# Kernel start-up: latent loading, normalisation and turning shared out differently between the queues and engines

A Trainium2 kernel in raw Bass, reviewed for correctness before it was run.

## The reference

~~~python
import numpy as np
import jax
import jax.numpy as jnp
def _softmax(x, axis=-1):
    return jax.nn.softmax(x, axis=axis)
def _gelu(x):
    return jax.nn.gelu(x, approximate=True)
def _silu(x):
    return jax.nn.silu(x)
def _sigmoid(x):
    return jax.nn.sigmoid(x)
def _layernorm(x, axis=-1, eps=1e-05):
    m = jnp.mean(x, axis=axis, keepdims=True)
    v = jnp.var(x, axis=axis, keepdims=True)
    return (x - m) / jnp.sqrt(v + eps)
def _scatter_add(tgt, idx, src, axis=0):
    return tgt.at[idx].add(src)
def _segment_sum(src, seg, n):
    return jax.ops.segment_sum(src, seg, n)
kernel_name = 'mk_perceiver_d1_seqx_r4_7f30c4'
def setup_inputs(seed: int=0):
    np.random.seed(seed)
    _w = jnp.asarray
    def _rec_inputs():
        import jax
        import jax.numpy as jnp
        _rk = jax.random.key(seed)
        x = -0.0005207 + 1.001 * jax.random.normal(jax.random.fold_in(_rk, 1), (16, 64, 256), jnp.float32)
        _lenS = 64 - jax.random.randint(jax.random.fold_in(_rk, 7), (16,), 0, max(1, 64 // 4) + 1, jnp.int32)
        _lenS2 = 1024 - jax.random.randint(jax.random.fold_in(_rk, 8), (16,), 0, max(1, 1024 // 4) + 1, jnp.int32)
        _ctx_1024P = jax.random.normal(jax.random.fold_in(_rk, 11), (16, 16, 256), jnp.float32)
        _ctx_1024c = jax.random.dirichlet(jax.random.fold_in(_rk, 511), 0.3 * jnp.ones((16,), jnp.float32), (16, 1024))
        _ctx_1024t = jnp.einsum('bsk,bkd->bsd', _ctx_1024c, _ctx_1024P)
        _ctx_1024t = _ctx_1024t * jax.lax.rsqrt(jnp.mean(jnp.square(_ctx_1024t)) + 1e-12) * 0.953939
        ctx_1024 = -1.52775e-05 + 0.999936 * (_ctx_1024t + 0.3 * jax.random.normal(jax.random.fold_in(_rk, 611), (16, 1024, 256), jnp.float32))
        return (x, ctx_1024)
    x, ctx_1024 = _rec_inputs()
    def _L0_xattn_setup():
        import jax, jax.numpy as jnp
        import numpy as np
        DIM = 256
        HEADS = 16
        DHEAD = 64
        INNER = HEADS * DHEAD
        EPS = 1e-05
        def layer_norm(x, g, b):
            mu = jnp.mean(x, axis=-1, keepdims=True)
            var = jnp.mean(jnp.square(x - mu), axis=-1, keepdims=True)
            return (x - mu) * jax.lax.rsqrt(var + EPS) * g + b
        def apply_rope(x, cos, sin):
            d2 = x.shape[-1] // 2
            x1, x2 = (x[..., :d2], x[..., d2:])
            return jnp.concatenate([x1 * cos - x2 * sin, x2 * cos + x1 * sin], axis=-1)
        key = jax.random.key(seed)
        ks = jax.random.split(key, 10)
        B, N, S = (8, 64, 1024)
        latents = jax.random.normal(ks[0], (B, N, DIM), dtype=jnp.float32)
        context = jax.random.normal(ks[1], (B, S, DIM), dtype=jnp.float32)
        cos = jax.random.uniform(ks[2], (S, DHEAD // 2), dtype=jnp.float32)
        sin = jax.random.uniform(ks[3], (S, DHEAD // 2), dtype=jnp.float32)
        init = lambda k, shp, fan_in: jax.random.normal(k, shp, dtype=jnp.float32) / np.sqrt(fan_in)
        return {'latents': latents, 'context': context, 'cos': cos, 'sin': sin, 'ln_lat_g': jnp.ones((DIM,), jnp.float32), 'ln_lat_b': jnp.zeros((DIM,), jnp.float32), 'ln_ctx_g': jnp.ones((DIM,), jnp.float32), 'ln_ctx_b': jnp.zeros((DIM,), jnp.float32), 'Wq': init(ks[4], (DIM, INNER), DIM), 'Wkv': init(ks[5], (DIM, 2 * INNER), DIM), 'Wo': init(ks[6], (INNER, DIM), INNER), 'bo': jnp.zeros((DIM,), jnp.float32)}
    _L0_xattn_all = _L0_xattn_setup()
    _L0_xattn_in = {k: v for k, v in _L0_xattn_all.items() if k in ('cos', 'sin', 'ln_lat_g', 'ln_lat_b', 'ln_ctx_g', 'ln_ctx_b', 'Wq', 'Wkv', 'Wo', 'bo')}
    del _L0_xattn_all
    def _L0_attn_setup():
        import jax, jax.numpy as jnp
        import numpy as np
        B, T, C = (2, 512, 256)
        H, M = (16, 64)
        D = C // H
        key = jax.random.key(seed)
        ks = jax.random.split(key, 6)
        x = jax.random.normal(ks[0], (B, T, C), dtype=jnp.float32)
        Wqkv = jax.random.normal(ks[1], (3 * C, C), dtype=jnp.float32) / np.sqrt(C)
        bqkv = jax.random.normal(ks[2], (3 * C,), dtype=jnp.float32) * 0.02
        Wout = jax.random.normal(ks[3], (C, C), dtype=jnp.float32) / np.sqrt(C)
        bout = jax.random.normal(ks[4], (C,), dtype=jnp.float32) * 0.02
        proj = jax.random.normal(ks[5], (H, D, M), dtype=jnp.float32) / np.sqrt(D)
        return {'x': x, 'Wqkv': Wqkv, 'bqkv': bqkv, 'Wout': Wout, 'bout': bout, 'proj': proj}
    _L0_attn_all = _L0_attn_setup()
    _L0_attn_in = {k: v for k, v in _L0_attn_all.items() if k in ('Wqkv', 'bqkv', 'Wout', 'bout', 'proj')}
    del _L0_attn_all
    def _L0_ffn_setup():
        import jax, jax.numpy as jnp
        import numpy as np
        D_MODEL, D_FF, N_EXPERTS, TOP_K = (256, 1024, 8, 2)
        key = jax.random.key(seed)
        k0, k1, k2, k3 = jax.random.split(key, 4)
        x = jax.random.normal(k0, (2, 512, D_MODEL), dtype=jnp.float32)
        Wg = jax.random.normal(k1, (D_MODEL, N_EXPERTS), dtype=jnp.float32) * 0.02
        W1 = jax.random.normal(k2, (N_EXPERTS, D_MODEL, D_FF), dtype=jnp.float32) * 0.02
        b1 = jnp.zeros((N_EXPERTS, D_FF), dtype=jnp.float32)
        W2 = jax.random.normal(k3, (N_EXPERTS, D_FF, D_MODEL), dtype=jnp.float32) * 0.02
        b2 = jnp.zeros((N_EXPERTS, D_MODEL), dtype=jnp.float32)
        return {'x': x, 'Wg': Wg, 'W1': W1, 'b1': b1, 'W2': W2, 'b2': b2}
    _L0_ffn_all = _L0_ffn_setup()
    _L0_ffn_in = {k: v for k, v in _L0_ffn_all.items() if k in ('Wg', 'W1', 'b1', 'W2', 'b2')}
    del _L0_ffn_all
    return {'x': x, 'ctx_1024': ctx_1024, 'L0_xattn_cos': _L0_xattn_in['cos'], 'L0_xattn_sin': _L0_xattn_in['sin'], 'L0_xattn_ln_lat_g': _L0_xattn_in['ln_lat_g'], 'L0_xattn_ln_lat_b': _L0_xattn_in['ln_lat_b'], 'L0_xattn_ln_ctx_g': _L0_xattn_in['ln_ctx_g'], 'L0_xattn_ln_ctx_b': _L0_xattn_in['ln_ctx_b'], 'L0_xattn_Wq': _L0_xattn_in['Wq'], 'L0_xattn_Wkv': _L0_xattn_in['Wkv'], 'L0_xattn_Wo': _L0_xattn_in['Wo'], 'L0_xattn_bo': _L0_xattn_in['bo'], 'L0_attn_Wqkv': _L0_attn_in['Wqkv'], 'L0_attn_bqkv': _L0_attn_in['bqkv'], 'L0_attn_Wout': _L0_attn_in['Wout'], 'L0_attn_bout': _L0_attn_in['bout'], 'L0_attn_proj': _L0_attn_in['proj'], 'L0_ffn_Wg': _L0_ffn_in['Wg'], 'L0_ffn_W1': _L0_ffn_in['W1'], 'L0_ffn_b1': _L0_ffn_in['b1'], 'L0_ffn_W2': _L0_ffn_in['W2'], 'L0_ffn_b2': _L0_ffn_in['b2']}
def reference(x, ctx_1024, L0_xattn_cos, L0_xattn_sin, L0_xattn_ln_lat_g, L0_xattn_ln_lat_b, L0_xattn_ln_ctx_g, L0_xattn_ln_ctx_b, L0_xattn_Wq, L0_xattn_Wkv, L0_xattn_Wo, L0_xattn_bo, L0_attn_Wqkv, L0_attn_bqkv, L0_attn_Wout, L0_attn_bout, L0_attn_proj, L0_ffn_Wg, L0_ffn_W1, L0_ffn_b1, L0_ffn_W2, L0_ffn_b2):
    import jax
    import jax.numpy as jnp
    def _L0_xattn_ref(latents, context, cos, sin, ln_lat_g, ln_lat_b, ln_ctx_g, ln_ctx_b, Wq, Wkv, Wo, bo):
        import jax, jax.numpy as jnp
        import numpy as np
        DIM = 256
        HEADS = 16
        DHEAD = 64
        INNER = HEADS * DHEAD
        EPS = 1e-05
        def layer_norm(x, g, b):
            mu = jnp.mean(x, axis=-1, keepdims=True)
            var = jnp.mean(jnp.square(x - mu), axis=-1, keepdims=True)
            return (x - mu) * jax.lax.rsqrt(var + EPS) * g + b
        def apply_rope(x, cos, sin):
            d2 = x.shape[-1] // 2
            x1, x2 = (x[..., :d2], x[..., d2:])
            return jnp.concatenate([x1 * cos - x2 * sin, x2 * cos + x1 * sin], axis=-1)
        b, n, _ = latents.shape
        s = context.shape[1]
        lat = layer_norm(latents, ln_lat_g, ln_lat_b)
        ctx = layer_norm(context, ln_ctx_g, ln_ctx_b)
        q = (lat @ Wq).reshape(b, n, HEADS, DHEAD).transpose(0, 2, 1, 3)
        kv = ctx @ Wkv
        k, v = jnp.split(kv, 2, axis=-1)
        k = k.reshape(b, s, HEADS, DHEAD).transpose(0, 2, 1, 3)
        v = v.reshape(b, s, HEADS, DHEAD).transpose(0, 2, 1, 3)
        k = apply_rope(k, cos[None, None], sin[None, None])
        scale = DHEAD ** (-0.5)
        attn = jnp.einsum('bhnd,bhsd->bhns', q, k) * scale
        attn = jnp.clip(attn, -11.0, 11.0)
        attn = jax.nn.softmax(attn, axis=-1)
        out = jnp.einsum('bhns,bhsd->bhnd', attn, v)
        out = out.transpose(0, 2, 1, 3).reshape(b, n, INNER)
        return out @ Wo + bo
    def _L0_attn_ref(x, Wqkv, bqkv, Wout, bout, proj):
        import jax, jax.numpy as jnp
        import numpy as np
        B, T, C = (2, 512, 256)
        H, M = (16, 64)
        D = C // H
        b, t, c = x.shape
        h, d, m = proj.shape
        qkv = x @ Wqkv.T + bqkv
        q, k, v = jnp.split(qkv, 3, axis=-1)
        to_heads = lambda z: z.reshape(b, t, h, d).transpose(0, 2, 1, 3)
        q, k, v = (to_heads(q), to_heads(k), to_heads(v))
        qf, kf, vf = (q.astype(jnp.float32), k.astype(jnp.float32), v.astype(jnp.float32))
        pf = proj.astype(jnp.float32)
        q_prime = jax.nn.relu(jnp.einsum('bhtd,hdm->bhtm', qf, pf))
        k_prime = jax.nn.relu(jnp.einsum('bhtd,hdm->bhtm', kf, pf))
        k_cumsum = jnp.cumsum(k_prime, axis=2)
        kv_prod = jnp.einsum('bhtm,bhtd->bhtmd', k_prime, vf)
        kv_cumsum = jnp.cumsum(kv_prod, axis=2)
        context = jnp.einsum('bhtm,bhtmd->bhtd', q_prime, kv_cumsum)
        norm = jnp.einsum('bhtm,bhtm->bht', q_prime, k_cumsum)
        out = context / (norm[..., None] + 1e-06)
        out = out.astype(x.dtype).transpose(0, 2, 1, 3).reshape(b, t, c)
        return out @ Wout.T + bout
    def _L0_ffn_ref(x, Wg, W1, b1, W2, b2):
        import jax, jax.numpy as jnp
        import numpy as np
        D_MODEL, D_FF, N_EXPERTS, TOP_K = (256, 1024, 8, 2)
        B = x.shape[:-1]
        xs = x.reshape(-1, x.shape[-1])
        T = xs.shape[0]
        gate_logits = xs @ Wg
        weights, sel = jax.lax.top_k(gate_logits, TOP_K)
        weights = jax.nn.softmax(weights.astype(jnp.float32), axis=1).astype(x.dtype)
        h = jax.nn.relu(jnp.einsum('td,edf->etf', xs, W1) + b1[:, None, :])
        out_e = jnp.einsum('etf,efd->etd', h, W2) + b2[:, None, :]
        tok = jnp.arange(T)
        picked = out_e[sel, tok[:, None]]
        out = jnp.einsum('tk,tkd->td', weights, picked)
        return out.reshape(*B, x.shape[-1])
    x = x + _L0_xattn_ref(_layernorm(x, axis=-1), ctx_1024, L0_xattn_cos, L0_xattn_sin, L0_xattn_ln_lat_g, L0_xattn_ln_lat_b, L0_xattn_ln_ctx_g, L0_xattn_ln_ctx_b, L0_xattn_Wq, L0_xattn_Wkv, L0_xattn_Wo, L0_xattn_bo)
    x = x + _L0_attn_ref(_layernorm(x, axis=-1), L0_attn_Wqkv, L0_attn_bqkv, L0_attn_Wout, L0_attn_bout, L0_attn_proj)
    x = x + _L0_ffn_ref(_layernorm(x, axis=-1), L0_ffn_Wg, L0_ffn_W1, L0_ffn_b1, L0_ffn_W2, L0_ffn_b2)
    return x
_drawn_inputs = setup_inputs
def setup_inputs(seed=0):
    import zlib
    import numpy as np
    out = dict(_drawn_inputs(seed))
    spreads = {'L0_xattn_ln_lat_g': (1.0, 0.6),
     'L0_xattn_ln_lat_b': (0.0, 0.44),
     'L0_xattn_ln_ctx_g': (1.0, 0.2),
     'L0_xattn_ln_ctx_b': (0.0, 0.1),
     'L0_xattn_bo': (0.0, 0.1),
     'L0_ffn_b1': (0.0, 0.318),
     'L0_ffn_b2': (0.0, 0.1)}
    factors = {'L0_xattn_cos': 4.66, 'L0_xattn_sin': 4.359, 'L0_attn_bout': 3.288}
    for name, (base, spread) in spreads.items():
        noise = np.random.default_rng([zlib.crc32(name.encode()), seed]).standard_normal(out[name].shape)
        drawn = base * np.exp(spread * noise) if base else spread * noise
        out[name] = jnp.asarray(drawn.astype(out[name].dtype))
    for name, factor in factors.items():
        out[name] = (out[name] * factor).astype(out[name].dtype)
    return out
~~~

## The kernel before

This version passed the check below.

Parts that the change does not touch are left out, as marked.

~~~python
from contextlib import ExitStack
import numpy as np
import concourse.bass as bass
from concourse import mybir
F32 = mybir.dt.float32
F32R = mybir.dt.float32r
U32 = mybir.dt.uint32
I32 = mybir.dt.int32
ALU = mybir.AluOpType
ACT = mybir.ActivationFunctionType
P = 128
B, N, D = 16, 64, 256
S = 1024
H, DH = 16, 64
HALF = DH // 2
INNER = H * DH
KC = D // P
PAIRS = H // 2
ST = S // P
TOK = B * N
TT = TOK // P
STEPS = B * PAIRS
TILES = B * ST
EPS = 1e-5
CLIP = 11.0
SCALE = DH ** -0.5
LOW, HIGH = float(np.exp(-CLIP)), float(np.exp(CLIP))
F = 1024
FT = F // P
E = 8
TOPK = 2
ROWS = P
GROUPS = (TOPK * TOK + E * (ROWS - 1)) // ROWS
EARLY_TILES = 5
EARLY = -(-(TOPK * EARLY_TILES * P - E * (ROWS - 1)) // ROWS)
LATE = GROUPS - EARLY
GT = GROUPS + 1
AH, AD, AM = 16, 16, 64
CH = TOK // 2
APAIRS = AH // 2
WB, XB = 3, 3
def build(nc, x, ctx_1024, cos, sin, lat_g, lat_b, ctx_g, ctx_b, Wq, Wkv, Wo, bo, Wqkv, bqkv, Wout, bout, proj,
          Wg, W1, b1, W2, b2, out):
    with ExitStack() as ctx:
        def sem(name):
            return ctx.enter_context(nc.semaphore(name))
        def sb(name, shape, dt=F32, scope=ctx):
            return scope.enter_context(nc.sbuf_tensor(name, shape, dt))
# ... lines 49 to 107 left out
        p_lo = sb("p_lo", [P, 2, S], F32R, xattn)
        xl = raw[:, 1]
        qo = sb("qo", [P, PAIRS, TOK], F32, xattn)
        xattn.close()
# ... lines 112 to 181 left out
        x_slots = nc.dram_tensor("x_slots", [E * TOK + ROWS, D + 2], F32, kind="Internal").ap()
        acc = out.rearrange("b n d -> (b n) d")
        bank = ctx.enter_context(nc.psum_tensor("bank", [P, 8, 512], F32))
# ... lines 185 to 188 left out
        pr_by_head = pr[:].rearrange("p (t h n) -> p h t n", h=2, n=N)
        wq_ld, wk_ld, wv_ld, wo_ld, cs_ld, vec_ld, affine_ld = (sem(n) for n in ("wq_ld", "wk_ld", "wv_ld", "wo_ld", "cs_ld", "vec_ld", "affine_ld"))
        x_ld = [sem(f"x_ld{i}") for i in range(2)]
        ctx_ld = [sem(f"ctx_ld{i}") for i in range(2)]
        vec2_ld, wout_ld, misc_ld, b2_ld, proj_ld = (sem(n) for n in ("vec2_ld", "wout_ld", "misc_ld", "b2_ld", "proj_ld"))
# ... lines 194 to 216 left out
        ident_done, consts_done = sem("ident_done"), sem("consts_done")
        xl_bn, xl_stats, xl_var, xl_rstd, xl_norm = sem("xl_bn"), sem("xl_stats"), sem("xl_var"), sem("xl_rstd"), sem("xl_norm")
        xl_nmr_done, xl_norm_act = sem("xl_nmr_done"), sem("xl_norm_act")
        latT_ps, latT_done, latT_dve = sem("latT_ps"), sem("latT_done"), sem("latT_dve")
        wk_hi_done, wk_lo_done, scaled = sem("wk_hi_done"), sem("wk_lo_done"), sem("scaled")
        crep_done, tab_ps, tab_done = sem("crep_done"), sem("tab_ps"), sem("tab_done")
        q_ps, q_act, q_dve = sem("q_ps"), sem("q_act"), sem("q_dve")
        bn_done, stats_done, var_done, rstd_done, xhat_done = sem("bn_done"), sem("stats_done"), sem("var_done"), sem("rstd_done"), sem("xhat_done")
# ... lines 225 to 248 left out
        def lat_bank(t, k):
            return bank[:, ((7, 6, 5, 4), (0, 1, 2, 3))[k][t] if t < TT // 2 else 7 - t % 2, k * P:(k + 1) * P]
        def wq_part(whole, n):
            return whole.rearrange("p t d -> p (t d)")[:, 0:KC * INNER].rearrange("p (k n) -> p k n", k=KC)[:, :, n * 2 * P:(n + 1) * 2 * P]
        def wq_high(n):
            return wq_part(x_hi[:, 1], n)
        def wq_low(n):
            return wq_part(x_lo[:, 1], n)
        def lat_part(part, u):
            return part[:, 1, :, S // 2 + u * P:S // 2 + (u + 1) * P]
        def y_bank(t):
            return bank[:, t if t < 2 else 4, 0:D]
        def q_bank(g, c):
            return bank[:, (2, 3, 4, 2, 3, 4, 6, 7)[g] if c else g % 4, :]
        block = ctx.enter_context(nc.Block())
        @block.sync
        def _(sp):
            def ctx_rows(b):
                return ctx_1024[b].rearrange("(p t) d -> p t d", t=ST)
            sp.dma_start(cs_raw[:, 0], cos.rearrange("(p t) i -> p t i", t=ST)).then_inc(cs_ld, 16)
            sp.dma_start(cs_raw[:, 1], sin.rearrange("(p t) i -> p t i", t=ST)).then_inc(cs_ld, 16)
            for i in range(2):
                half = slice(i * TT // 2, (i + 1) * TT // 2)
                sp.dma_start(xl[:, half], x.rearrange("b n d -> (b n) d").rearrange("(t p) d -> p t d", p=P)[:, half]).then_inc(x_ld[i], 16)
            for i, v in enumerate((lat_g, lat_b)):
                sp.dma_start(vec_rows[i * KC:(i + 1) * KC, :], v.rearrange("(k p) -> k p", p=P)).then_inc(vec_ld, 16)
            kv = Wkv.rearrange("(k p) n -> p k n", p=P)
            sp.dma_start(wq_raw[:], Wq.rearrange("(k p) n -> p k n", p=P)).then_inc(wq_ld, 16)
            sp.dma_start(raw[:, 0], ctx_rows(0)).then_inc(ctx_ld[0], 16)
            sp.dma_start(ctx_scale[:], ctx_g.partition_broadcast(P)).then_inc(affine_ld, 16)
            sp.dma_start(ctx_shift[:], ctx_b.partition_broadcast(P)).then_inc(affine_ld, 16)
            sp.dma_start(wk_raw[:], kv[:, :, 0:INNER]).then_inc(wk_ld, 16)
            sp.dma_start(wv[:], kv[:, :, INNER:2 * INNER]).then_inc(wv_ld, 16)
            sp.wait_ge(latT_ps, TT)
            sp.dma_start(raw[:, 1], ctx_rows(1)).then_inc(ctx_ld[1], 16)
            sp.wait_ge(fill_done, 2)
            sp.dma_start(x_slots[E * TOK:, :], fill[:]).then_inc(fill_st, 16)
            for r in range(KC):
                for h in range(2):
                    sp.dma_start(wout_raw[:, r, h * P:(h + 1) * P].rearrange("p (g d) -> p g d", d=AD),
                                 Wout[r * P:(r + 1) * P, :].rearrange("p (g h d) -> p h g d", h=2, d=AD)[:, h]).then_inc(wout_ld, 16)
            sp.dma_start(vec_rows2[0:E * FT, :], b1.rearrange("e (f p) -> (e f) p", p=P)).then_inc(vec2_ld, 16)
            sp.dma_start(vec_rows2[E * FT:, :], bqkv[0:2 * D].rearrange("(r p) -> r p", p=P)).then_inc(vec2_ld, 16)
            sp.dma_start(wg[:], Wg.rearrange("(k p) e -> p k e", p=P)).then_inc(misc_ld, 16)
            sp.wait_ge(feat_w_zero, 1)
            for h in range(AH):
                r = h % 8 * AD
                sp.dma_start(feat_w[r:r + AD, h // 8, h % 2 * AM:(h % 2 + 1) * AM], proj[h]).then_inc(proj_ld, 16)
            def step(j):
                if there(j + 2):
                    i = j % 2
                    wait(sp, kw_done, j + 3)
                    for r in range(4):
# ... lines 302 to 313 left out
            for j in range(STEPS):
                step(j)
                if j in (STEPS - 14, STEPS - 13):
                    half = slice((j - STEPS + 14) * TT // 2, (j - STEPS + 15) * TT // 2)
                    sp.wait_ge(x_lo_done, TILES - ST)
                    sp.wait_ge(xT_ps, TILES - ST)
                    sp.dma_start(raw[:, 0, half], x.rearrange("b n d -> (b n) d").rearrange("(t p) d -> p t d", p=P)[:, half]).then_inc(x2_ld, 16)
                if j in (STEPS - 10, STEPS - 9):
                    half = slice((j - STEPS + 10) * PAIRS // 2, (j - STEPS + 11) * PAIRS // 2)
                    sp.wait_ge(k_ps, STEPS - PAIRS)
                    sp.dma_start(wo[:, half], Wo.rearrange("(g p) n -> p g n", p=P)[:, half]).then_inc(wo_ld, 16)
                if j in (STEPS - 7, STEPS - 6):
                    i = j - STEPS + 7
# ... lines 327 to 385 left out
        @block.gpsimd
        def _(pool):
            pool.memset(ident[:], 1.0).then_inc(ident_done, 1)
            pool.wait_ge(ident_done, 1)
            pool.affine_select(out=ident[:], in_=ident[:], compare_op=ALU.is_equal, fill=0.0, base=0,
                               pattern=[[-1, P]], channel_multiplier=1).then_inc(ident_done, 1)
            pool.memset(fill[:], 0.0).then_inc(fill_done, 1)
            pool.wait_ge(fill_done, 1)
            pool.iota(fill[:, D:D + 1], [[1, 1]], base=TOK, channel_multiplier=1, allow_small_or_imprecise_dtypes=True).then_inc(fill_done, 1)
            pool.wait_ge(consts_done, 1)
            pool.memset(feat_w[:], 0.0).then_inc(feat_w_zero, 1)
            pool.memset(cvec[:, 0:1], -0.5)
            pool.memset(cvec[:, 1:2], EPS)
            pool.memset(vbd[:], 0.0).then_inc(vbd_zero, 1)
            pool.wait_ge(vbd_zero, 1)
            for b in range(2):
                at = b * (AD + 1) + AD
                pool.memset(vbd[b * N:(b + 1) * N, :, :, at:at + 1], 1.0).then_inc(vbd_ones, 1)
                pool.wait_ge(vbd_ones, b + 1)
            for c in range(2):
                t = slice(c * TT // 2, (c + 1) * TT // 2)
                eps = consts[:, 3:4].to_broadcast([P, TT // 2])
                pool.wait_ge(xl_stats, (c + 1) * TT // 2)
                pool.tensor_tensor(xl_vpe[:, t], xl_mom[:, t, 1], eps, ALU.add).then_inc(xl_var, 1)
                pool.wait_ge(xl_var, 3 * c + 1)
                pool.tensor_tensor(xl_sum[:, t], xl_vpe[:, t], eps, ALU.mult).then_inc(xl_var, 1)
                pool.wait_ge(xl_var, 3 * c + 2)
                pool.tensor_tensor(xl_vpe[:, t], xl_sum[:, t], xl_mom[:, t, 1], ALU.add).then_inc(xl_var, 1)
                pool.wait_ge(xl_var, 3 * c + 3)
                pool.tensor_tensor(xl_rsd[:, t], xl_vpe[:, t], consts[:, 2:3].to_broadcast([P, TT // 2]), ALU.pow).then_inc(xl_rstd, 1)
                pool.wait_ge(xl_rstd, c + 1)
                pool.tensor_tensor(xl_sum[:, t], xl_mom[:, t, 0], xl_rsd[:, t], ALU.mult).then_inc(xl_nmr_done, 1)
                pool.wait_ge(xl_nmr_done, 2 * c + 1)
                pool.tensor_scalar(xl_nmr[:, t], xl_sum[:, t], -1.0, None, ALU.mult).then_inc(xl_nmr_done, 1)
            def step(j):
                if there(j + 1):
                    i = (j + 1) % 2
                    wait(pool, ku_done, j + 2)
                    if j > 0:
                        pool.wait_ge(clamp_done, j + 1)
                    pool.wait_ge(sw_ld[i], ((j + 1) // 2 + 1) * 64)
                    pool.tensor_tensor(kr[:, i], kr[:, i], ksw[:, i], ALU.add).then_inc(kr_done, 1)
                if there(j + 7):
                    b, t = place(j + 7)
                    wait(pool, x_hi_done, j + 8)
                    pool.tensor_tensor(x_lo[:, b, t], raw[:, b, t], x_hi[:, b, t, 0:D].bitcast(F32), ALU.subtract).then_inc(x_lo_done, 1)
                if ST <= j + 12 and there(j + 12):
                    i = (j + 12) % 2
                    wait(pool, stats_done, j + 13)
                    pool.tensor_tensor(ve[:, i:i + 1], mv[:, i, 1:2], consts[:, 3:4], ALU.add).then_inc(var_done, 1)
                    wait(pool, var_done, j + 13)
                    pool.tensor_tensor(rstd[:, i:i + 1], ve[:, i:i + 1], consts[:, 2:3], ALU.pow).then_inc(rstd_done, 1)
            def constants():
                pool.memset(square[:], 1.0).then_inc(mask_done, 1)
# ... lines 440 to 446 left out
            for c in range(2):
                t = slice(c * ST // 2, (c + 1) * ST // 2)
                pool.wait_ge(stats_done, (c + 1) * ST // 2)
                pool.wait_ge(xl_norm_act, (2, 6)[c])
                pool.tensor_tensor(xl_vpe[:, t], xl_mom[:, t, 1], consts[:, 3:4].to_broadcast([P, ST // 2]), ALU.add).then_inc(var_done, ST // 2)
                pool.wait_ge(var_done, (c + 1) * ST // 2)
                pool.tensor_tensor(xl_rsd[:, t], xl_vpe[:, t], consts[:, 2:3].to_broadcast([P, ST // 2]), ALU.pow).then_inc(rstd_done, ST // 2)
            constants()
            for j in range(-12, 0):
# ... lines 456 to 484 left out
                if 0 <= s - 1:
                    moment_scale(1, s - 1)
                if 0 <= s - 2:
                    scatter(s - 2)
                if s == 0:
                    moment_scale(0, 2)
                if s + 1 < TT:
                    output_bias(s + 1)
            def add_rows(g):
                pool.wait_ge(ys_done, g + 1)
                if g >= 1:
                    pool.wait_ge(ys_st, 16 * g)
                pool.indirect_dma_start(acc, bass.IndirectOffsetOnAxis(ap=result_no[:, g % 2:g % 2 + 1], axis=0), ys[:, g % 2], None,
                                        bounds_check=TOK - 1, oob_is_err=False, compute_op=ALU.add).then_inc(ys_st, 16)
            pool.wait_ge(acc_st, 16 * TT)
            add_rows(0)
            scatter(TT - 1)
            for g in range(1, GROUPS):
                add_rows(g)
        @block.scalar
        def _(act):
            for f, tab in enumerate((ctab, stab)):
                act.wait_ge(tab_ps, f + 1)
                act.copy(tab[:], (psK, psS)[f]).then_inc(tab_done, 1)
            act.wait_ge(vec_ps, 1)
            act.copy(vecs[:].rearrange("p v k -> p (v k)"), psZ[:, 0:2 * KC]).then_inc(vec_done, 1)
            def lat_turned(t):
                if t == 0:
                    act.wait_ge(vec_done, 1)
                act.wait_ge(latT_ps, t + 1)
                for k in range(1 if t < TT // 2 else KC):
                    last = act.activation(latT[:, k, t * P:(t + 1) * P], lat_bank(t, k), ACT.Identity,
                                          bias=vecs[:, 1, k:k + 1], scale=vecs[:, 0, k:k + 1])
                last.then_inc(latT_done, 1)
            def key_weights(k):
                act.wait_ge(wk_ld, 16)
                act.copy(wk_hi[:, k], wk_raw[:, k]).then_inc(wk_hi_done, 1)
            def step(j):
                if there(j - 3):
                    wait(act, o_ps, j - 2)
                    wait(act, o_done, j - 3)
                    act.copy(o_part[:], psO[1]).then_inc(o_half, 1)
                if there(j):
# ... lines 528 to 546 left out
                if there(j + 10):
                    b, t = place(j + 10)
                    wait(act, xT_ps, j + 11)
                    if t == 0:
                        wait(act, k_ps, j + 10 - PAIRS)
                    act.copy(ct_hi[:, b, :, t * P:(t + 1) * P], psT[:, 0:D].rearrange("p (k c) -> p k c", k=KC)).then_inc(ct_hi_done, 1)
                if j >= STEPS - 10:
                    late_turns(j)
                if there(j - 2):
                    wait(act, zt_ps, j - 1)
                    wait(act, o_ps, j - 2)
                    act.copy(zts[:], psZT[:, 0:D]).then_inc(zts_done, 1)
            def queries(g, c):
                act.wait_ge(q_ps, PAIRS * c + g + 1)
                act.copy(qo[:, g, c * 512:(c + 1) * 512], q_bank(g, c)).then_inc(q_act, 1)
            def latents_high(u):
                act.wait_ge(latT_done, TT // 2 + u + 1)
                act.copy(lat_part(ct_hi, u), latT[:, :, (TT // 2 + u) * P:(TT // 2 + u + 1) * P]).then_inc(part_hi_done, 1)
            def latents_normalised(t):
                act.wait_ge(xl_nmr_done, 2 * (t // (TT // 2)) + 2)
                act.activation(xl[:, t], xl[:, t], ACT.Identity, bias=xl_nmr[:, t:t + 1], scale=xl_rsd[:, t:t + 1]).then_inc(xl_norm_act, 1)
            latents_normalised(2)
            latents_normalised(3)
            for t in range(TT // 2):
                lat_turned(t)
            for t in range(TT // 2, TT):
                latents_normalised(t)
            act.wait_ge(wq_ld, 16)
            for n in range(PAIRS // 2):
                act.copy(wq_high(n), wq_raw[:, :, n * 2 * P:(n + 1) * 2 * P]).then_inc(part_hi_done, 1)
            key_weights(0)
            key_weights(1)
            for g in range(PAIRS):
                queries(g, 0)
                if g >= 1:
                    step(g - 11)
                if g < TT // 2:
                    lat_turned(TT // 2 + g)
                if 0 <= g - 3 < TT // 2:
                    latents_high(g - 3)
            queries(0, 1)
            step(-3)
            queries(2, 1)
# ... lines 590 to 692 left out
                if EARLY < g < GROUPS - 2:
                    second_high(g)
        @block.vector
        def _(dve):
            for c, v in ((2, -0.5), (3, EPS)):
                dve.memset(consts[:, c:c + 1], v)
            dve.memset(x_hi[:, 0, :, D:D + 2].bitcast(F32), 1.0)
            dve.memset(rz[:], 0.0).then_inc(consts_done, 1)
            dve.wait_ge(cs_ld, 32)
            for f in range(2):
                for r in range(4):
                    o = crep[:, f, :, r * HALF:(r + 1) * HALF]
                    last = dve.tensor_scalar(o, cs_raw[:, f], -1.0 if f == 1 and r % 2 == 1 else 1.0, None, ALU.mult)
            last.then_inc(crep_done, 1)
            for t in range(TT):
                if t % (TT // 2) == 0:
                    dve.wait_ge(x_ld[t // (TT // 2)], 16)
                dve.bn_stats(xl_st6[:, t], xl[:, t]).then_inc(xl_bn, 1)
                dve.wait_ge(xl_bn, t + 1)
                dve.bn_aggr(xl_mom[:, t], xl_st6[:, t]).then_inc(xl_stats, 1)
            dve.wait_ge(xl_rstd, 1)
            for t in range(2):
                dve.tensor_scalar(xl[:, t], xl[:, t], xl_mom[:, t, 0:1], xl_rsd[:, t:t + 1], ALU.subtract, ALU.mult).then_inc(xl_norm, 1)
            dve.wait_ge(vec_done, 1)
            for u in range(TT // 2):
                dve.wait_ge(latT_ps, u + 1)
                dve.tensor_scalar(latT[:, 1, u * P:(u + 1) * P], lat_bank(u, 1), vecs[:, 0, 1:2], vecs[:, 1, 1:2], ALU.mult, ALU.add).then_inc(latT_dve, 1)
            def key_weights(k):
                dve.wait_ge(wk_ld, 16)
                dve.wait_ge(wk_hi_done, k + 1)
                dve.tensor_tensor(wk_lo[:, k], wk_raw[:, k], wk_hi[:, k].bitcast(F32), ALU.subtract).then_inc(wk_lo_done, 1)
            def outputs(j):
                if there(j):
                    col = j // PAIRS * N
                    wait(dve, o_half, j + 1)
                    dve.tensor_tensor(qo[:, j % PAIRS, col:col + N], psO[0], o_part[:], ALU.add).then_inc(o_done, 1)
            def moments_of(n):
                return (xl_mom[:, n, 0:1], xl_rsd[:, n:n + 1]) if n < ST else (mv[:, n % 2, 0:1], rstd[:, n % 2:n % 2 + 1])
            def queries(b):
                dve.tensor_copy(qs[:, b % 2], qo[:, :, b * N:(b + 1) * N]).then_inc(qs_done, 1)
            def centred(j):
                if there(j + 11):
                    b, t = place(j + 11)
                    wait(dve, rstd_done, j + 12)
                    dve.scalar_tensor_tensor(out=raw[:, b, t], in0=raw[:, b, t], scalar=moments_of(j + 11)[0], in1=ctx_scale[:],
                                             op0=ALU.subtract, op1=ALU.mult).then_inc(scaled, 1)
            def clamped(j):
                if there(j):
                    wait(dve, exp_done, j + 1)
                    dve.tensor_scalar(pr[:], pr[:], LOW, HIGH, ALU.max, ALU.min).then_inc(clamp_done, 1)
            def shifted(j):
                if there(j + 11):
                    b, t = place(j + 11)
                    wait(dve, scaled, j + 12)
                    dve.scalar_tensor_tensor(out=raw[:, b, t], in0=raw[:, b, t], scalar=moments_of(j + 11)[1], in1=ctx_shift[:],
                                             op0=ALU.mult, op1=ALU.add).then_inc(xhat_done, 1)
            def counted(j):
                if ST <= j + 12 and there(j + 12):
# ... lines 751 to 754 left out
            def sines(j):
                if there(j + 2):
                    i = j % 2
                    wait(dve, k_ps, j + 3)
                    wait(dve, s_ps, j + 1)
                    dve.tensor_tensor(kw[:, i], psK, stab[:], ALU.mult).then_inc(kw_done, 1)
            def moments_taken(j):
                if ST <= j + 12 and there(j + 12):
# ... lines 763 to 765 left out
            def cosines(j):
                if there(j + 2):
                    i = j % 2
                    dve.tensor_tensor(kr[:, i], psK, ctab[:], ALU.mult).then_inc(ku_done, 1)
            def context_low(j):
                if there(j + 10):
                    b, t = place(j + 10)
                    cols = slice(t * P, (t + 1) * P)
                    wait(dve, ct_hi_done, j + 11)
                    dve.tensor_tensor(ct_lo[:, b, :, cols], psT[:, 0:D].rearrange("p (k c) -> p k c", k=KC),
# ... lines 776 to 814 left out
            for t in range(ST):
# ... lines 816 to 818 left out
                dve.wait_ge(bn_done, t + 1)
                dve.bn_aggr(xl_mom[:, t], xl_st6[:, t]).then_inc(stats_done, 1)
            dve.wait_ge(affine_ld, 32)
            step(-11)
# ... lines 823 to 844 left out
            query_weights_low(2)
            dve.wait_ge(tab_done, 2)
            step(-2)
            half_queries(3)
# ... lines 849 to 859 left out
            def normalise(c, t):
# ... lines 861 to 864 left out
                to = xn_all[:, 0, t, 0:D] if c else xn[:, t % 2]
                dve.tensor_scalar(to, raw[:, 0, t], mom[:, c, t, 0:1], rsd[:, c, t:t + 1], ALU.subtract, ALU.mult).then_inc(xn_done[c], 1)
            def projected(t):
                dve.wait_ge(y_ps, t + 1)
# ... lines 869 to 871 left out
            def values(t):
# ... lines 873 to 876 left out
                for b in range(2):
                    rows, at = slice(b * N, (b + 1) * N), b * (AD + 1)
                    last = dve.tensor_tensor(vbd[rows, t % 2, :, at:at + AD], bank[rows, 6, 0:D].rearrange("p (h d) -> p h d", h=AH),
                                             v_bias[rows, :].rearrange("p (h d) -> p h d", h=AH), ALU.add)
                last.then_inc(v_done, 1)
            def masked(t):
                dve.wait_ge(am_ps, t + 1)
                for h in range(2):
                    dve.tensor_tensor(am[:, t % 2, h], bank[:, h].rearrange("p (g c) -> p g c", g=APAIRS),
                                      mask[:].unsqueeze(1).to_broadcast([P, APAIRS, N]), ALU.mult).then_inc(am_done, 1)
            def result(t):
                i = t % 2
# ... lines 889 to 896 left out
                dve.tensor_tensor(att[:, i].rearrange("p b (g d) -> p g b d", g=APAIRS), cv[:, :, :, 0:AD],
                                  rec[:, i, 1].unsqueeze(3).to_broadcast([P, APAIRS, 2, AD]), ALU.mult).then_inc(att_done, 1)
            def residual(t):
                dve.wait_ge(w_ps, t + 1)
# ... lines 901 to 923 left out
            def gates(t):
# ... lines 925 to 928 left out
                dve.wait_ge(gate_done, 2 * t + 2)
                dve.tensor_tensor(xn_all[:, 1, t, D + 1:D + 2], gate[:, 1, t:t + 1], xn_all[:, 0, t, D + 1:D + 2], ALU.mult).then_inc(row_done, 1)
            def slots(t):
                gates(t)
                dve.wait_ge(rank_ps, t + 1)
                dve.tensor_tensor(of_slot[:, t], bank[:, 7, 0:E], slot_0[:], ALU.add).then_inc(slot_step, 1)
                dve.wait_ge(slot_step, 3 * t + 1)
                dve.tensor_tensor(slot_of[:, t], pick[:, :, t], of_slot[:, t].unsqueeze(1).to_broadcast([P, TOPK, E]), ALU.mult).then_inc(slot_step, 1)
                dve.wait_ge(slot_step, 3 * t + 2)
                dve.tensor_reduce(slot_f[:, :, t], slot_of[:, t], mybir.AxisListType.X, ALU.add).then_inc(slot_step, 1)
# ... lines 939 to 972 left out
            def group_experts(rows_of, thresholds, op, first, n, done, early=None):
                k = TOK // ROWS
                ranks = iota[:, 0:n].unsqueeze(2).to_broadcast([P, n, E])
                dve.tensor_tensor(n_over[:], rows_of.unsqueeze(2).to_broadcast([P, E, k]), thresholds[:].unsqueeze(1).to_broadcast([P, E, k]),
                                  op).then_inc(count_done, 1)
                dve.wait_ge(count_done, done + 1)
                dve.tensor_reduce(n_exp[:, 0], n_over[:], mybir.AxisListType.X, ALU.add).then_inc(count_done, 1)
                dve.wait_ge(count_done, done + 2)
                if early is not None:
                    dve.tensor_tensor(n_exp[:, 0], n_exp[:, 0], early, ALU.add).then_inc(count_done, 1)
                    done += 1
                    dve.wait_ge(count_done, done + 2)
                dve.tensor_tensor(n_upto[:], n_exp[:, 0].unsqueeze(1).to_broadcast([P, E, E]), upto[:], ALU.mult).then_inc(count_done, 1)
                dve.wait_ge(count_done, done + 3)
                dve.tensor_reduce(n_exp[:, 1], n_upto[:], mybir.AxisListType.X, ALU.add).then_inc(count_done, 1)
                dve.wait_ge(count_done, done + 4)
                dve.tensor_tensor(group_cmp[:, 0:n], ranks, n_exp[:, 1].unsqueeze(1).to_broadcast([P, n, E]), ALU.is_ge).then_inc(count_done, 1)
                dve.tensor_tensor(n_exp[:, 2], n_exp[:, 1], n_exp[:, 0], ALU.subtract).then_inc(count_done, 1)
                dve.wait_ge(count_done, done + 5)
# ... lines 992 to 994 left out
            def group_rows(first, n, done, early=None):
                ranks = iota[:, 0:n].unsqueeze(2).to_broadcast([P, n, E])
                dve.tensor_tensor(group_in[:, 0:n], ranks, n_exp[:, 2].unsqueeze(1).to_broadcast([P, n, E]), ALU.is_ge).then_inc(count_done, 1)
                dve.wait_ge(count_done, done + 1)
                dve.tensor_tensor(group_in[:, 0:n], group_in[:, 0:n], group_cmp[:, 0:n], ALU.subtract).then_inc(count_done, 1)
                if early is not None:
                    dve.tensor_tensor(n_exp[:, 2], n_exp[:, 2], early, ALU.add).then_inc(count_done, 1)
                    done += 1
                    dve.wait_ge(count_done, done + 2)
                dve.scalar_tensor_tensor(out=n_exp[:, 3], in0=n_exp[:, 2], scalar=-float(ROWS), in1=slot_0[:], op0=ALU.mult, op1=ALU.add).then_inc(count_done, 1)
                dve.tensor_scalar(group_r[:, 0:n], iota[:, 0:n], float(ROWS), 1.0 - E * TOK, ALU.mult, ALU.add).then_inc(count_done, 1)
                dve.wait_ge(count_done, done + 4)
                dve.tensor_tensor(group_v[:, 0:n], group_r[:, 0:n].unsqueeze(2).to_broadcast([P, n, E]),
                                  n_exp[:, 3].unsqueeze(1).to_broadcast([P, n, E]), ALU.add).then_inc(count_done, 1)
                dve.wait_ge(count_done, done + 5)
                dve.tensor_tensor(group_v[:, 0:n], group_v[:, 0:n], group_in[:, 0:n], ALU.mult).then_inc(count_done, 1)
                dve.wait_ge(count_done, done + 6)
                dve.tensor_reduce(group_r[:, 0:n], group_v[:, 0:n], mybir.AxisListType.X, ALU.add).then_inc(count_done, 1)
# ... lines 1013 to 1054 left out
            def second_bias(g):
                if g == 0:
                    dve.wait_ge(b2_ld, 16)
                e = expert_of(dve, g)
                dve.tensor_scalar(gb2[:, g % 2], b2_all[:, bass.ds(e, 1)].rearrange("p o d -> p (o d)"), xs[:, g % XB, D + 1:D + 2], None, ALU.mult).then_inc(gb2_done, 1)
            def weighted_rows(g):
                dve.wait_ge(gb2_done, g + 1)
                dve.wait_ge(e_ps, g + 1)
                dve.scalar_tensor_tensor(out=ys[:, g % 2], in0=bank[:, 4, 0:D], scalar=xs[:, g % XB, D + 1:D + 2], in1=gb2[:, g % 2],
                                         op0=ALU.mult, op1=ALU.add).then_inc(ys_done, 1)
            result(TT - 1)
            gating(TT - 2)
# ... lines 1067 to 1086 left out
            def split(g, c):
# ... lines 1088 to 1092 left out
                n = 2 * (g - EARLY) + c + 1
                half = slice(c * FT // 2 * ROWS, (c + 1) * FT // 2 * ROWS)
                h = raw[:, 1, g % 2 * 4 + 2 * c:g % 2 * 4 + 2 * c + 2].rearrange("p t d -> p (t d)")
                dve.tensor_copy(h_hi[:, g % 2, half], h).then_inc(h_split, 1)
                dve.wait_ge(h_split, 2 * n - 1)
                dve.tensor_tensor(h_lo[g % 2][:, half], h, h_hi[:, g % 2, half].bitcast(F32), ALU.subtract).then_inc(h_split, 1)
            def second_low(g):
                e = expert_of(dve, g)
# ... lines 1101 to 1125 left out
            split(GROUPS - 2, 1)
            second_bias(GROUPS - 2)
            second_low(GROUPS - 1)
            numbers_of(GROUPS - 2)
            weighted_rows(GROUPS - 2)
            split(GROUPS - 1, 0)
            split(GROUPS - 1, 1)
            second_bias(GROUPS - 1)
            numbers_of(GROUPS - 1)
            weighted_rows(GROUPS - 1)
        @block.tensor
        def _(pe):
            pe.wait_ge(ident_done, 2)
            pe.wait_ge(crep_done, 1)
            for f in range(2):
                for t in range(ST):
                    last = pe.transpose((psK, psS)[f][:, t * P:(t + 1) * P], crep[:, f, t], ident[:])
                last.then_inc(tab_ps, 1)
            pe.wait_ge(vec_ld, 32)
            pe.transpose(psZ[:, 0:2 * KC], vec_rows[:], ident[0:2 * KC, 0:2 * KC]).then_inc(vec_ps, 1)
            def turn_lat(t):
                if t < 2:
                    pe.wait_ge(xl_norm, t + 1)
                else:
                    pe.wait_ge(xl_norm_act, t - 1)
                if t == 0:
                    pe.wait_ge(tab_done, 2)
                    pe.wait_ge(vec_done, 1)
                if t >= TT // 2:
                    pe.wait_ge(latT_done, (1, 2, 5, 6)[t - TT // 2])
                for k in range(KC):
                    last = pe.transpose(lat_bank(t, k), xl[:, t, k * P:(k + 1) * P], ident[:])
                last.then_inc(latT_ps, 1)
            def step(j):
                if there(j):
                    b, g = place(j)
                    wait(pe, kr_done, j + 1)
                    wait(pe, exp_done, j)
                    if g == 0:
                        pe.wait_ge(qs_done, j // PAIRS + 1)
                    for t in range(ST):
                        for c in range(2):
                            at = t * P + c * N
                            for h in range(2):
                                rows = slice(h * DH, (h + 1) * DH)
                                last = pe.matmul(heads[c * N:(c + 1) * N, h, t], kr[rows, j % 2, at:at + N], qs[rows, b, g], start=True, stop=True)
                    last.then_inc(s_ps, 1)
                if j in (STEPS - 2, STEPS - 1):
                    project_heads(j - STEPS + 2, 0, PAIRS)
                if there(j + 2):
                    b, g = place(j + 2)
                    w = slice(g * P, (g + 1) * P)
                    wait(pe, ku_done, j + 2)
                    if g == 0:
                        wait(pe, ct_lo_done, j + 2 + PAIRS)
                    for c in range(2):
                        cols = slice(c * 512, (c + 1) * 512)
                        parts = [(l, r, k) for k in range(KC) for l, r in ((wk_hi, ct_hi), (wk_hi, ct_lo), (wk_lo, ct_hi))]
                        for m, (l, r, k) in enumerate(parts):
# ... lines 1185 to 1209 left out
                if there(j - 1):
# ... lines 1211 to 1216 left out
                    for t in range(ST):
                        c = slice(t * P, (t + 1) * P)
                        pe.matmul(psZ[:, 0:D + 2], p_hi[:, i, c], x_hi[:, b, t], start=(t == 0), stop=False, skip_group_check=True)
                        pe.matmul(psZ[:, 0:D], p_hi[:, i, c], x_lo[:, b, t], start=False, stop=False, skip_group_check=True)
                        last = pe.matmul(psZ[:, 0:D + 2], p_lo[:, i, c], x_hi[:, b, t], start=False, stop=(t == ST - 1), skip_group_check=True)
                    last.then_inc(z_ps, 1)
                if there(j - 2):
# ... lines 1224 to 1226 left out
                    for k in range(KC):
                        for r in range(2):
                            rows = slice(r * DH, (r + 1) * DH)
                            for h in range(2):
                                last = pe.matmul(psO[r][h * DH:(h + 1) * DH], wv[rows, k, g * P + h * DH:g * P + (h + 1) * DH],
                                                 zts[rows, k * P + h * N:k * P + (h + 1) * N], start=(k == 0), stop=(k == KC - 1))
                    last.then_inc(o_ps, 1)
            def queries(g, c):
                if g == 0:
                    pe.wait_ge(latT_done, (c + 1) * TT // 2)
                    if c == 0:
                        pe.wait_ge(latT_dve, TT // 2)
                        pe.wait_ge(tab_done, 2)
                        pe.wait_ge(wq_ld, 16)
                if c == 0 and g >= 4:
                    pe.wait_ge(q_act, g - 3)
# ... lines 1243 to 1250 left out
                else:
                    pe.wait_ge(part_lo_done, (5, 5, 6, 6, 7, 7, 8, 8)[g])
                    lat_hi, lat_lo = ct_hi[:, 1, :, S // 2:S], ct_lo[:, 1, :, S // 2:S]
                    w = slice(g % 2 * P, (g % 2 + 1) * P)
                    parts = [(l, r, k) for k in range(KC) for l, r in ((wq_high(g // 2), lat_hi), (wq_high(g // 2), lat_lo), (wq_low(g // 2), lat_hi))]
                    for m, (l, r, k) in enumerate(parts):
# ... lines 1257 to 1530 left out
_INS = ['x', 'ctx_1024', 'L0_xattn_cos', 'L0_xattn_sin', 'L0_xattn_ln_lat_g', 'L0_xattn_ln_lat_b', 'L0_xattn_ln_ctx_g',
        'L0_xattn_ln_ctx_b', 'L0_xattn_Wq', 'L0_xattn_Wkv', 'L0_xattn_Wo', 'L0_xattn_bo', 'L0_attn_Wqkv', 'L0_attn_bqkv',
        'L0_attn_Wout', 'L0_attn_bout', 'L0_attn_proj', 'L0_ffn_Wg', 'L0_ffn_W1', 'L0_ffn_b1', 'L0_ffn_W2', 'L0_ffn_b2']
_OUTS = [((16, 64, 256), 'float32')]
def kernel(**inputs):
# ... lines 1536 to 1541 left out
    for name in _INS:
        a = _np.ascontiguousarray(inputs[name])
        arrays[f"in_{name}_dram"] = a
        args.append(nc.dram_tensor(f"in_{name}_dram", a.shape, _mybir.dt.from_np(a.dtype), kind="ExternalInput").ap())
    for i, (shape, dtype) in enumerate(_OUTS):
        dt = _mybir.dt.from_np(_np.dtype(dtype))
        args.append(nc.dram_tensor(f"out_{i}_dram", shape, dt, kind="ExternalOutput").ap())
# ... lines 1549 to 1553 left out
~~~

## The change

The change shortens the path from the first load to the first latent transposes. The first half of `x` is loaded from the scalar engine's queue, and the key weights wait behind the query weights. GpSimd computes the variance term with one fused `tensor_scalar` in place of two `tensor_tensor` instructions. The vector engine normalises latent tile 2 as well as 0 and 1, and the tensor engine waits for each table or vector copy only at the first transpose that needs its bank again.

~~~diff
--- before.py
+++ after.py
@@ -266,18 +266,17 @@
             def ctx_rows(b):
                 return ctx_1024[b].rearrange("(p t) d -> p t d", t=ST)
             sp.dma_start(cs_raw[:, 0], cos.rearrange("(p t) i -> p t i", t=ST)).then_inc(cs_ld, 16)
             sp.dma_start(cs_raw[:, 1], sin.rearrange("(p t) i -> p t i", t=ST)).then_inc(cs_ld, 16)
-            for i in range(2):
-                half = slice(i * TT // 2, (i + 1) * TT // 2)
-                sp.dma_start(xl[:, half], x.rearrange("b n d -> (b n) d").rearrange("(t p) d -> p t d", p=P)[:, half]).then_inc(x_ld[i], 16)
+            sp.dma_start(xl[:, TT // 2:TT], x.rearrange("b n d -> (b n) d").rearrange("(t p) d -> p t d", p=P)[:, TT // 2:TT]).then_inc(x_ld[1], 16)
             for i, v in enumerate((lat_g, lat_b)):
                 sp.dma_start(vec_rows[i * KC:(i + 1) * KC, :], v.rearrange("(k p) -> k p", p=P)).then_inc(vec_ld, 16)
             kv = Wkv.rearrange("(k p) n -> p k n", p=P)
             sp.dma_start(wq_raw[:], Wq.rearrange("(k p) n -> p k n", p=P)).then_inc(wq_ld, 16)
             sp.dma_start(raw[:, 0], ctx_rows(0)).then_inc(ctx_ld[0], 16)
             sp.dma_start(ctx_scale[:], ctx_g.partition_broadcast(P)).then_inc(affine_ld, 16)
             sp.dma_start(ctx_shift[:], ctx_b.partition_broadcast(P)).then_inc(affine_ld, 16)
+            sp.wait_ge(wq_ld, 16)
             sp.dma_start(wk_raw[:], kv[:, :, 0:INNER]).then_inc(wk_ld, 16)
             sp.dma_start(wv[:], kv[:, :, INNER:2 * INNER]).then_inc(wv_ld, 16)
             sp.wait_ge(latT_ps, TT)
             sp.dma_start(raw[:, 1], ctx_rows(1)).then_inc(ctx_ld[1], 16)
@@ -403,16 +402,13 @@
                 pool.memset(vbd[b * N:(b + 1) * N, :, :, at:at + 1], 1.0).then_inc(vbd_ones, 1)
                 pool.wait_ge(vbd_ones, b + 1)
             for c in range(2):
                 t = slice(c * TT // 2, (c + 1) * TT // 2)
-                eps = consts[:, 3:4].to_broadcast([P, TT // 2])
                 pool.wait_ge(xl_stats, (c + 1) * TT // 2)
-                pool.tensor_tensor(xl_vpe[:, t], xl_mom[:, t, 1], eps, ALU.add).then_inc(xl_var, 1)
-                pool.wait_ge(xl_var, 3 * c + 1)
-                pool.tensor_tensor(xl_sum[:, t], xl_vpe[:, t], eps, ALU.mult).then_inc(xl_var, 1)
-                pool.wait_ge(xl_var, 3 * c + 2)
+                pool.tensor_scalar(xl_sum[:, t], xl_mom[:, t, 1], EPS, EPS, ALU.add, ALU.mult).then_inc(xl_var, 1)
+                pool.wait_ge(xl_var, 2 * c + 1)
                 pool.tensor_tensor(xl_vpe[:, t], xl_sum[:, t], xl_mom[:, t, 1], ALU.add).then_inc(xl_var, 1)
-                pool.wait_ge(xl_var, 3 * c + 3)
+                pool.wait_ge(xl_var, 2 * c + 2)
                 pool.tensor_tensor(xl_rsd[:, t], xl_vpe[:, t], consts[:, 2:3].to_broadcast([P, TT // 2]), ALU.pow).then_inc(xl_rstd, 1)
                 pool.wait_ge(xl_rstd, c + 1)
                 pool.tensor_tensor(xl_sum[:, t], xl_mom[:, t, 0], xl_rsd[:, t], ALU.mult).then_inc(xl_nmr_done, 1)
                 pool.wait_ge(xl_nmr_done, 2 * c + 1)
@@ -502,8 +498,9 @@
             for g in range(1, GROUPS):
                 add_rows(g)
         @block.scalar
         def _(act):
+            act.dma_start(xl[:, 0:TT // 2], x.rearrange("b n d -> (b n) d").rearrange("(t p) d -> p t d", p=P)[:, 0:TT // 2]).then_inc(x_ld[0], 16)
             for f, tab in enumerate((ctab, stab)):
                 act.wait_ge(tab_ps, f + 1)
                 act.copy(tab[:], (psK, psS)[f]).then_inc(tab_done, 1)
             act.wait_ge(vec_ps, 1)
@@ -564,9 +561,8 @@
                 act.copy(lat_part(ct_hi, u), latT[:, :, (TT // 2 + u) * P:(TT // 2 + u + 1) * P]).then_inc(part_hi_done, 1)
             def latents_normalised(t):
                 act.wait_ge(xl_nmr_done, 2 * (t // (TT // 2)) + 2)
                 act.activation(xl[:, t], xl[:, t], ACT.Identity, bias=xl_nmr[:, t:t + 1], scale=xl_rsd[:, t:t + 1]).then_inc(xl_norm_act, 1)
-            latents_normalised(2)
             latents_normalised(3)
             for t in range(TT // 2):
                 lat_turned(t)
             for t in range(TT // 2, TT):
@@ -710,9 +706,9 @@
                 dve.bn_stats(xl_st6[:, t], xl[:, t]).then_inc(xl_bn, 1)
                 dve.wait_ge(xl_bn, t + 1)
                 dve.bn_aggr(xl_mom[:, t], xl_st6[:, t]).then_inc(xl_stats, 1)
             dve.wait_ge(xl_rstd, 1)
-            for t in range(2):
+            for t in range(3):
                 dve.tensor_scalar(xl[:, t], xl[:, t], xl_mom[:, t, 0:1], xl_rsd[:, t:t + 1], ALU.subtract, ALU.mult).then_inc(xl_norm, 1)
             dve.wait_ge(vec_done, 1)
             for u in range(TT // 2):
                 dve.wait_ge(latT_ps, u + 1)
@@ -1143,14 +1139,15 @@
                 last.then_inc(tab_ps, 1)
             pe.wait_ge(vec_ld, 32)
             pe.transpose(psZ[:, 0:2 * KC], vec_rows[:], ident[0:2 * KC, 0:2 * KC]).then_inc(vec_ps, 1)
             def turn_lat(t):
-                if t < 2:
+                if t < 3:
                     pe.wait_ge(xl_norm, t + 1)
                 else:
-                    pe.wait_ge(xl_norm_act, t - 1)
-                if t == 0:
-                    pe.wait_ge(tab_done, 2)
+                    pe.wait_ge(xl_norm_act, t - 2)
+                if t in (0, 2):
+                    pe.wait_ge(tab_done, t // 2 + 1)
+                if t == 3:
                     pe.wait_ge(vec_done, 1)
                 if t >= TT // 2:
                     pe.wait_ge(latT_done, (1, 2, 5, 6)[t - TT // 2])
                 for k in range(KC):
~~~

## The check

The check is the build for the chip, then a run in the instruction-level simulator with its race detector on. The run must end, and the outputs must be finite and agree with the reference within bounds. The ways it can end:

A. it passes
B. a data race: two accesses to the same memory (SBUF, PSUM or DRAM) that nothing orders, a PSUM bank conflict among them
C. a semaphore race: a wait that different increments can meet, or an increment or clear that is not ordered with a wait and can change what the wait sees
D. deadlock or hang: instructions wait on each other for ever, whether the build finds the cycle, the simulator stops, or the run times out
E. NaN or inf turns up in an output or on the way
F. wrong values: finite, but they differ from the reference by more than the check allows
G. a read of memory that was never written or still holds another tile's data, or an access out of bounds
H. the build refuses the kernel: no space, an operand or instruction that the hardware rules do not allow, or a check of the builder such as low-precision accumulation
I. the chip stops the program with an error

## The review, before the run

**Constants.** TOK = 1024, so TT = 8 and TT // 2 = 4. ST is also 8.

**Least trusted: the count of `xl_norm_act`.**
- Before, the scalar engine ran `latents_normalised(2)`, `latents_normalised(3)` and then t = 4..7. Each call does `.then_inc(xl_norm_act, 1)`, so the total was 6.
- After, tile 2 belongs to the vector engine. The scalar engine runs t = 3 and t = 4..7, so the total is 5.
- `turn_lat` was adapted: `pe.wait_ge(xl_norm_act, t - 2)` asks for 1..5 at t = 3..7, which fits.
- The semaphore has a second reader. Ahead of `constants()`, GpSimd's loop over the context statistics has `pool.wait_ge(xl_norm_act, (2, 6)[c])`. It guards the reuse of `xl_vpe` and `xl_rsd`, which the scalar engine reads as `scale`. No hunk of the diff touches it.
- At c = 0 the wait for 2 is now met by tiles 3 and 4, which is later than needed but reachable.
- At c = 1 the wait for 6 can never be met, because the semaphore stops at 5. No other shown line increments it. The old `turn_lat(7)` wait for 6 agrees with six being the former full count.

**What follows from the stall.**
- GpSimd stops before the second `pool.tensor_tensor(xl_rsd[:, t], ..., ALU.pow).then_inc(rstd_done, ST // 2)`, so `rstd_done` stays at 4.
- `centred(j)` on the vector engine waits for `rstd_done` at j + 12. At j = -7 it asks for 5 and blocks.
- Context tile 4 is never scaled. The context transposes, keys and scores behind it starve, and the run cannot end.

**Other changed places.**
- `xl_var`: two increments per half, with waits at 2c+1 and 2c+2, so 1, 2, 3, 4. This matches.
- Fused variance: `(mom + EPS) * EPS`, then `+ mom`, is the same expression as before. `xl_sum` is written, waited on and read on one engine, with a semaphore between.
- `xl_norm`: three increments; `turn_lat` waits for 1, 2, 3 at t = 0, 1, 2. This matches.
- `xl_rsd[:, 0:3]` read by the vector engine, then overwritten by GpSimd at c = 0: the vector engine waits for `latT_ps` of the turned tiles before its context statistics. GpSimd waits for `stats_done` ≥ 4, so the order holds.
- `x_ld[0]` and `x_ld[1]`: one DMA of 16 each, into disjoint halves of `xl`. The vector engine waits for each before `bn_stats`. A plain load from the scalar queue is legal.
- `sp.wait_ge(wq_ld, 16)`: the query-weight load is issued earlier on the same queue with no dependency, so it cannot block for ever.
- PSUM banks for t = 0..3 are (7,0), (6,1), (5,2), (4,3). The new waits fit `psK` in banks 0–1, `psS` in 2–3 and `psZ` in 4. The definitions are not shown, but the `q_bank` choices agree. A different layout would make this a bank conflict.
- Later reuse of banks 7 and 6 by t ≥ 4 still waits on `latT_done` (1, 2, 5, 6), and that count is unchanged.
- Reload of `raw[:, 1]` still waits for `latT_ps` ≥ TT.
- Numerics: tile 2 becomes `(x - mean) * rstd` instead of `x * rstd - mean * rstd`; the difference is rounding.

**Chances.** A 2%, B 2%, C 1%, D 93%, E 0%, F 1%, G 0%, H 1%, I 0%.

Forecast: D.

## The result

The version deadlocked.

~~~text
DeadlockException: Deadlock detected!
simulate(): machine quiescent with 29 timeline(s) still parked — deadlock:
  core 0 I-11691: parked on SemWait { wait: SyncWait { sync_type: semaphore, id: 222, ant_name: Some("xhat_done"), wait_mode: sem_ge_imm, wait_value: Some(5), wait_reg: None }, receive_overhead_ns: 12 }
  core 0 I-1706: parked on SemWait { wait: SyncWait { sync_type: semaphore, id: 205, ant_name: Some("xl_norm_act"), wait_mode: sem_ge_imm, wait_value: Some(6), wait_reg: None }, receive_overhead_ns: 8 }
  core 0 I-3305: parked on SemWait { wait: SyncWait { sync_type: semaphore, id: 223, ant_name: Some("xT_ps"), wait_mode: sem_ge_imm, wait_value: Some(5), wait_reg: None }, receive_overhead_ns: 8 }
  core 0 I-3307: parked on DeviceAcquire { device: Engine { engine: Activation, component: WAIT_STAGE }, role: OTHER, parts: DeviceParts { mask: 65535, mode: 0 } }
  core 0 I-3309: parked on DeviceAcquire { device: Engine { engine: Activation, component: WAIT_STAGE }, role: OTHER, parts: DeviceParts { mask: 65535, mode: 0 } }
  core 0 I-3311: parked on DeviceAcquire { device: Engine { engine: Activation, component: WAIT_STAGE }, role: OTHER, parts: DeviceParts { mask: 65535, mode: 0 } }
  core 0 I-3313: parked on DeviceAcquire { device: Engine { engine: Activation, component: WAIT_STAGE }, role: OTHER, parts: DeviceParts { mask: 65535, mode: 0 } }
  core 0 I-3315: parked on DeviceAcquire { device: Engine { engine: Activation, component: WAIT_STAGE }, role: OTHER, parts: DeviceParts { mask: 65535, mode: 0 } }
  core 0 I-3317: parked on DeviceAcquire { device: Engine { engine: Activation, component: WAIT_STAGE }, role: OTHER, parts: DeviceParts { mask: 65535, mode: 0 } }
  core 0 I-3319: parked on DeviceAcquire { device: Engine { engine: Activation, component: WAIT_STAGE }, role: OTHER, parts: DeviceParts { mask: 65535, mode: 0 } }
  core 0 I-3321: parked on DeviceAcquire { device: Engine { engine: Activation, component: WAIT_STAGE }, role: OTHER, parts: DeviceParts { mask: 65535, mode: 0 } }
  core 0 I-3329: parked on DeviceAcquire { device: Engine { engine: Activation, component: ISSUE_QUEUE }, role: OTHER, parts: DeviceParts { mask: 65535, mode: 0 } }
  core 0 I-7097: parked on SemWait { wait: SyncWait { sync_type: semaphore, id: 221, ant_name: Some("rstd_done"), wait_mode: sem_ge_imm, wait_value: Some(5), wait_reg: None }, receive_overhead_ns: 7 }
  core 0 I-7099: parked on DeviceAcquire { device: Engine { engine: DVE, component: WAIT_STAGE }, role: OTHER, par
~~~

## The repair

A later version passed the same check. Against the failing version:

~~~diff
--- before.py
+++ after.py
@@ -437,19 +437,20 @@
                 pool.iota(iota[:], [[1, GT]], base=0, channel_multiplier=0, allow_small_or_imprecise_dtypes=True)
                 pool.memset(ones[:], 1.0)
                 pool.memset(before[:, 0], 0.0).then_inc(lin_consts, 1)
                 pool.wait_ge(mask_done, 1)
                 pool.affine_select(out=square[:], in_=square[:], compare_op=ALU.is_ge, fill=0.0, base=0,
                                    pattern=[[1, P]], channel_multiplier=-1).then_inc(mask_done, 1)
             for c in range(2):
                 t = slice(c * ST // 2, (c + 1) * ST // 2)
                 pool.wait_ge(stats_done, (c + 1) * ST // 2)
-                pool.wait_ge(xl_norm_act, (2, 6)[c])
+                pool.wait_ge(xl_norm, 3)
+                pool.wait_ge(xl_norm_act, (1, 5)[c])
                 pool.tensor_tensor(xl_vpe[:, t], xl_mom[:, t, 1], consts[:, 3:4].to_broadcast([P, ST // 2]), ALU.add).then_inc(var_done, ST // 2)
                 pool.wait_ge(var_done, (c + 1) * ST // 2)
                 pool.tensor_tensor(xl_rsd[:, t], xl_vpe[:, t], consts[:, 2:3].to_broadcast([P, ST // 2]), ALU.pow).then_inc(rstd_done, ST // 2)
             constants()
             for j in range(-12, 0):
                 step(j)
             for j in range(STEPS):
                 step(j)
             def moment_scale(c, t):
~~~

## Why

**The fault.** The change took one increment away from `xl_norm_act` and left one of the two waits shown on it at its old count.

Before, the scalar engine called `latents_normalised(2)`, `latents_normalised(3)` and then t = 4..7. Each call ends in `.then_inc(xl_norm_act, 1)`, which makes six. The change deletes `latents_normalised(2)` and widens the vector engine's loop to `for t in range(3):`. Tile 2 now counts on `xl_norm`, and `xl_norm_act` ends at 5.

`turn_lat` was adapted: `pe.wait_ge(xl_norm_act, t - 2)` asks for 1 to 5. GpSimd's loop before `constants()` was not, and still says `pool.wait_ge(xl_norm_act, (2, 6)[c])`.

**Order of events.**
1. At c = 0 the wait for 2 is met by tiles 3 and 4. The `pow` adds ST // 2 = 4, so `rstd_done` is 4.
2. At c = 1 GpSimd waits for 6. In code order, all five increments stand on the scalar engine ahead of its context steps. The scalar engine is already past them, because it is parked on `xT_ps`. The code shown holds no further increment, so this is a count that cannot be reached, not a cycle. It is I-1706, `xl_norm_act`, value 6.
3. The next four counts of `rstd_done` stand behind that wait in GpSimd's own program. So do the single counts in its `step`. The vector engine's `wait(dve, rstd_done, j + 12)` asks for 5 at j = -7, which is I-7097.
4. `centred` and `shifted` for that tile do not run, so `xhat_done` stays below 5 (I-11691).
5. The scalar engine's `wait(act, xT_ps, j + 11)` asks for 5 at j = -6 (I-3305). Its later instructions pile up in `WAIT_STAGE` and `ISSUE_QUEUE`.

**The repair.** The 5 in `(1, 5)[c]` removes the deadlock: GpSimd now waits for exactly the increments that exist.

It is a cure, because the guard still covers its readers. At c = 1 GpSimd overwrites columns 4..7 of `xl_rsd`, which the scalar engine reads as `scale` for tiles 4..7. Those are its second to fifth increments.

The 1 is not needed against the deadlock, since 2 was reachable and was passed. It is the exact count for tile 3, the only tile in columns 0..3 that the scalar engine still normalises.

`pool.wait_ge(xl_norm, 3)` has nothing to do with the deadlock. It names the vector engine's reads of `xl_rsd` for tiles 0..2 directly. An indirect order already existed: the vector engine waits for `latT_ps` up to 4 before the statistics that raise `stats_done`, and those turns wait for `xl_norm` up to 3.

**Not settled.** Whether `(2, 5)` alone would pass was not run. The bodies of `wait` and `there`, and the wait on `xhat_done`, are in lines left out. The trips above assume that `wait` passes its count unchanged, which agrees with the values printed.

## On a chip

The fault would hang a chip as well: the code shown holds five increments for a wait that asks for six, whatever the timing. This rests on the code and on the Trainium skill's page "Debugging Trainium Hangs", which lists unsatisfiable semaphore waits as a cause of kernel hangs and says that such an execute ends in a timeout; no chip run is shown.

## The review in hindsight

The review forecast D and named the cause. The step that decided it was to look past the adapted wait: "The semaphore has a second reader." It then set the new total of five against `pool.wait_ge(xl_norm_act, (2, 6)[c])`, a line outside every hunk.

It also used the former last wait in `turn_lat`, 6 at t = 7, as a check that six had been the full count.

The chain it gave agrees with the tool: GpSimd is parked at 6 and the vector engine on `rstd_done` at 5. The stuck value 4 and j = -7 follow from the code and are not printed.

One sentence is loose. It says the wait guards "the reuse of `xl_vpe` and `xl_rsd`, which the scalar engine reads as `scale`". In the code shown the scalar engine reads `xl_rsd` and `xl_nmr`; `xl_vpe` is read only by GpSimd. The verdict does not depend on this.

## What to carry to other kernels

When work moves from one engine to another, its increment may move to another semaphore. Recount the total of the semaphore that lost it and search the whole kernel for every wait on that semaphore, waits far from the edit and waits that guard the reuse of a buffer included. A wait above the total hangs the engine that reaches it, while a smaller stale wait may still be met by later increments, so check the largest one first. Then check that each lowered wait still covers every reader of the buffer, including the one that changed engine.
